# Attention phase: the TensorEngine's batch-load waits and the context-buffer release counts are restructured

A Trainium2 kernel in raw Bass, reviewed for correctness before it was run.

## The reference

~~~python
import numpy as np
import jax
import jax.numpy as jnp
def _softmax(x, axis=-1):
    return jax.nn.softmax(x, axis=axis)
def _gelu(x):
    return jax.nn.gelu(x, approximate=True)
def _silu(x):
    return jax.nn.silu(x)
def _sigmoid(x):
    return jax.nn.sigmoid(x)
def _layernorm(x, axis=-1, eps=1e-05):
    m = jnp.mean(x, axis=axis, keepdims=True)
    v = jnp.var(x, axis=axis, keepdims=True)
    return (x - m) / jnp.sqrt(v + eps)
def _scatter_add(tgt, idx, src, axis=0):
    return tgt.at[idx].add(src)
def _segment_sum(src, seg, n):
    return jax.ops.segment_sum(src, seg, n)
kernel_name = 'mk_adaln_d1_jaxref_r4_66d669'
def setup_inputs(seed: int=0):
    np.random.seed(seed)
    _w = jnp.asarray
    def _L0_attn_setup():
        import jax, jax.numpy as jnp
        import numpy as np
        H = 16
        E = 256
        D = E // H
        M = 256
        EPS = 1e-12
        key = jax.random.key(seed)
        ks = jax.random.split(key, 12)
        s = 0.02
        B, S = (8, 256)
        return {'hidden_states': jax.random.normal(ks[0], (B, S, E), jnp.float32), 'Wq': jax.random.normal(ks[1], (E, E), jnp.float32) * s, 'bq': jnp.zeros((E,), jnp.float32), 'Wk': jax.random.normal(ks[2], (E, E), jnp.float32) * s, 'bk': jnp.zeros((E,), jnp.float32), 'Wv': jax.random.normal(ks[3], (E, E), jnp.float32) * s, 'bv': jnp.zeros((E,), jnp.float32), 'dist_emb': jax.random.normal(ks[4], (2 * M - 1, D), jnp.float32) * s, 'Wo': jax.random.normal(ks[5], (E, E), jnp.float32) * s, 'bo': jnp.zeros((E,), jnp.float32), 'ln_gamma': jnp.ones((E,), jnp.float32), 'ln_beta': jnp.zeros((E,), jnp.float32)}
    _L0_attn_in = _L0_attn_setup()
    def _L0_ffn_setup():
        import jax, jax.numpy as jnp
        import numpy as np
        B, T, D_IN, D_OUT = (4, 512, 256, 256)
        N_EXPERTS, N_ACTIVE = (8, 2)
        key = jax.random.key(seed)
        k1, k2, k3, k4, k5 = jax.random.split(key, 5)
        s_in = 1.0 / np.sqrt(D_IN)
        x = jax.random.normal(k1, (B, T, D_IN), dtype=jnp.float32)
        w_router = jax.random.uniform(k2, (N_EXPERTS, D_IN), jnp.float32, -s_in, s_in)
        b_router = jax.random.uniform(k3, (N_EXPERTS,), jnp.float32, -s_in, s_in)
        w_experts = jax.random.uniform(k4, (N_EXPERTS, D_OUT, D_IN), jnp.float32, -s_in, s_in)
        b_experts = jax.random.uniform(k5, (N_EXPERTS, D_OUT), jnp.float32, -s_in, s_in)
        return {'x': x, 'w_router': w_router, 'b_router': b_router, 'w_experts': w_experts, 'b_experts': b_experts}
    _L0_ffn_in = _L0_ffn_setup()
    _L0_c = _w((lambda *s: np.random.randn(*s).astype(np.float32) * 0.05)(16, 256))
    _L0_wmod = _w((lambda *s: np.random.randn(*s).astype(np.float32) * 0.05)(256, 6 * 256) * 256 ** (-0.5))
    _d = {'L0_attn_hidden_states': _L0_attn_in['hidden_states'], 'L0_attn_Wq': _L0_attn_in['Wq'], 'L0_attn_bq': _L0_attn_in['bq'], 'L0_attn_Wk': _L0_attn_in['Wk'], 'L0_attn_bk': _L0_attn_in['bk'], 'L0_attn_Wv': _L0_attn_in['Wv'], 'L0_attn_bv': _L0_attn_in['bv'], 'L0_attn_dist_emb': _L0_attn_in['dist_emb'], 'L0_attn_Wo': _L0_attn_in['Wo'], 'L0_attn_bo': _L0_attn_in['bo'], 'L0_attn_ln_gamma': _L0_attn_in['ln_gamma'], 'L0_attn_ln_beta': _L0_attn_in['ln_beta'], 'L0_ffn_w_router': _L0_ffn_in['w_router'], 'L0_ffn_b_router': _L0_ffn_in['b_router'], 'L0_ffn_w_experts': _L0_ffn_in['w_experts'], 'L0_ffn_b_experts': _L0_ffn_in['b_experts'], 'L0_c': _L0_c, 'L0_wmod': _L0_wmod}
    _x0 = _d['L0_attn_hidden_states']
    _d['L0_attn_hidden_states'] = jax.random.normal(jax.random.fold_in(jax.random.key(seed), 1), (16, 512, 256), dtype=_x0.dtype)
    del _x0
    return _d
def reference(L0_attn_hidden_states, L0_attn_Wq, L0_attn_bq, L0_attn_Wk, L0_attn_bk, L0_attn_Wv, L0_attn_bv, L0_attn_dist_emb, L0_attn_Wo, L0_attn_bo, L0_attn_ln_gamma, L0_attn_ln_beta, L0_ffn_w_router, L0_ffn_b_router, L0_ffn_w_experts, L0_ffn_b_experts, L0_c, L0_wmod):
    def _L0_attn_ref(hidden_states, Wq, bq, Wk, bk, Wv, bv, dist_emb, Wo, bo, ln_gamma, ln_beta):
        import jax, jax.numpy as jnp
        import numpy as np
        H = 16
        E = 256
        D = E // H
        M = 256
        EPS = 1e-12
        B, S, _ = hidden_states.shape
        def heads(x):
            return x.reshape(B, S, H, D).transpose(0, 2, 1, 3)
        q = heads(hidden_states @ Wq + bq)
        k = heads(hidden_states @ Wk + bk)
        v = heads(hidden_states @ Wv + bv)
        scores = jnp.einsum('bhqd,bhkd->bhqk', q, k)
        pos_l = jnp.arange(S)[:, None]
        pos_r = jnp.arange(S)[None, :]
        dist_idx = pos_l - pos_r + M - 1
        pos_emb = dist_emb[dist_idx]
        rel_q = jnp.einsum('bhld,lrd->bhlr', q, pos_emb)
        rel_k = jnp.einsum('bhrd,lrd->bhlr', k, pos_emb)
        scores = (scores + rel_q + rel_k) / jnp.sqrt(jnp.asarray(D, scores.dtype))
        probs = jax.nn.softmax(scores, axis=-1)
        ctx = jnp.einsum('bhqk,bhkd->bhqd', probs, v)
        ctx = ctx.transpose(0, 2, 1, 3).reshape(B, S, E)
        h = ctx @ Wo + bo + hidden_states
        mu = jnp.mean(h, axis=-1, keepdims=True)
        var = jnp.mean(jnp.square(h - mu), axis=-1, keepdims=True)
        out = (h - mu) * jax.lax.rsqrt(var + EPS) * ln_gamma + ln_beta
        return out
    def _L0_ffn_ref(x, w_router, b_router, w_experts, b_experts):
        import jax, jax.numpy as jnp
        import numpy as np
        B, T, D_IN, D_OUT = (4, 512, 256, 256)
        N_EXPERTS, N_ACTIVE = (8, 2)
        gamma = jax.nn.softmax(jnp.einsum('btd,ed->bte', x, w_router) + b_router, axis=-1)
        _, expert_ids = jax.lax.top_k(gamma, N_ACTIVE)
        mask = (expert_ids[..., None] == jnp.arange(N_EXPERTS)).any(axis=-2)
        y_all = jnp.einsum('btd,eod->bteo', x, w_experts) + b_experts
        y = jnp.einsum('bte,bteo->bto', mask.astype(x.dtype), y_all)
        return y
    x = L0_attn_hidden_states
    mod = (_silu(L0_c) @ L0_wmod).reshape(L0_c.shape[0], 6, 1, -1)
    sa, ca, ga, sb, cb, gb = (mod[:, 0], mod[:, 1], mod[:, 2], mod[:, 3], mod[:, 4], mod[:, 5])
    ga = (2 * (ga >= 0) - 1) * jnp.maximum(jnp.abs(ga), 0.25)
    gb = (2 * (gb >= 0) - 1) * jnp.maximum(jnp.abs(gb), 0.25)
    h = _layernorm(x, axis=-1) * (1 + ca) + sa
    x = x + ga * _L0_attn_ref(h, L0_attn_Wq, L0_attn_bq, L0_attn_Wk, L0_attn_bk, L0_attn_Wv, L0_attn_bv, L0_attn_dist_emb, L0_attn_Wo, L0_attn_bo, L0_attn_ln_gamma, L0_attn_ln_beta)
    h = _layernorm(x, axis=-1) * (1 + cb) + sb
    x = x + gb * _L0_ffn_ref(h, L0_ffn_w_router, L0_ffn_b_router, L0_ffn_w_experts, L0_ffn_b_experts)
    return x
_drawn_inputs = setup_inputs
def setup_inputs(seed=0):
    import zlib
    import numpy as np
    out = dict(_drawn_inputs(seed))
    spreads = {'L0_attn_bq': (0.0, 0.8),
     'L0_attn_bk': (0.0, 2.0),
     'L0_attn_bv': (0.0, 0.38),
     'L0_attn_bo': (0.0, 0.308),
     'L0_attn_ln_gamma': (1.0, 0.2),
     'L0_attn_ln_beta': (0.0, 0.1)}
    factors = {'L0_attn_Wq': 8.0,
     'L0_attn_Wk': 8.0,
     'L0_attn_Wv': 7.136,
     'L0_attn_dist_emb': 8.0,
     'L0_attn_Wo': 3.45,
     'L0_ffn_b_experts': 4.674}
    for name, (base, spread) in spreads.items():
        noise = np.random.default_rng([zlib.crc32(name.encode()), seed]).standard_normal(out[name].shape)
        drawn = base * np.exp(spread * noise) if base else spread * noise
        out[name] = jnp.asarray(drawn.astype(out[name].dtype))
    for name, factor in factors.items():
        out[name] = (out[name] * factor).astype(out[name].dtype)
    return out
~~~

## The kernel before

This version passed the check below.

Parts that the change does not touch are left out, as marked.

~~~python
from contextlib import ExitStack
import concourse.bass as bass
from concourse import mybir
F32 = mybir.dt.float32
BF16 = mybir.dt.bfloat16
U32 = mybir.dt.uint32
ALU = mybir.AluOpType
ACT = mybir.ActivationFunctionType
P = 128
NB, S, E = 16, 512, 256
H = 16
D = E // H
M = 256
KC = E // P
TT = S // P
NE = 8
EPS_LN = 1e-5
EPS_ATTN = 1e-12
A_PARTS = (0, 1, 2, 0, 1, 0)
B_PARTS = (0, 0, 0, 1, 1, 2)
ROWS = len(A_PARTS) * D
SD = 3 * D
GB = P // H
NG = NB // GB
LW, RW = 64, 128
LC, RC = S // LW, S // RW
TAB = 2 * S
WIN = LW + RW
RPITCH = S * S + 1024
SA, CA1, GAG, GAB, SB, CB1, GB_ = range(7)
NMOD = 7
def later(engine, semaphore, value):
    if isinstance(value, int) and value <= 0:
        return
    engine.wait_ge(semaphore, value)
def rows_of(parts):
    runs, at = [], 0
    while at < len(parts):
        n = 1
        while at + n < len(parts) and parts[at + n] == parts[at] + n:
            n += 1
        runs.append((at * D, parts[at] * D, n * D))
        at += n
    return runs
A_RUNS, B_RUNS = rows_of(A_PARTS), rows_of(B_PARTS)
def modulation(nc, ins, mod_d, tab_d):
    ctx = ExitStack()
    with ctx:
        def sb(name, shape, dt=F32):
            return ctx.enter_context(nc.sbuf_tensor(name, shape, dt))
        def sem(name):
            return ctx.enter_context(nc.semaphore(name))
# ... lines 53 to 71 left out
        pm = ctx.enter_context(nc.psum_tensor("m_psum", [NB, 3, 512], F32))
# ... lines 73 to 76 left out
        mod_product = sem("m_mod_product")
        step = sem("m_step")
        t_step = sem("m_t_step")
        mod_done = sem("m_mod_done")
        table_done = sem("m_table_done")
        stored = sem("m_stored")
        with nc.Block() as block:
            @block.sync
            def _(sp):
# ... lines 86 to 109 left out
            def _(dve):
                done = [0, 0]
                def then(instruction):
                    done[0] += 1
                    instruction.then_inc(step, 1)
                    dve.wait_ge(step, done[0])
                def then_t(instruction):
                    done[1] += 1
# ... lines 118 to 155 left out
def projections(nc, ins, mod_d, h_d, qs_d, ks_d, qf_d, v_d, nb=NB):
    ctx = ExitStack()
    with ctx:
        def sb(name, shape, dt=F32):
            return ctx.enter_context(nc.sbuf_tensor(name, shape, dt))
        def ps(name, shape):
            return ctx.enter_context(nc.psum_tensor(name, shape, F32))
        def sem(name):
            return ctx.enter_context(nc.semaphore(name))
# ... lines 165 to 192 left out
        root_out = sem("a_root_out")
        step = sem("a_step")
        xn_done = sem("a_xn_done")
        h_step = sem("a_h_step")
# ... lines 197 to 212 left out
        with nc.Block() as block:
            @block.sync
            def _(sp):
# ... lines 216 to 243 left out
                for u in range(2):
                    load(1, u)
                    store(0, u)
                with sp.Fori(1, nb // 2 - 1) as pair:
                    for u in range(2):
                        load(pair + 1, u)
# ... lines 250 to 257 left out
            def _(pool):
# ... lines 259 to 272 left out
                for u in range(2):
                    modulate(0, u)
                with pool.Fori(1, nb // 2) as pair:
                    for u in range(2):
                        modulate(pair, u)
            @block.tensor
            def _(pe):
# ... lines 280 to 304 left out
                for u in range(2):
                    project(0, u)
                with pe.Fori(1, nb // 2) as pair:
                    for u in range(2):
                        project(pair, u)
            @block.scalar
            def _(act):
# ... lines 312 to 337 left out
                for u in range(2):
                    split(0, u)
                    take_root(1, u)
                with act.Fori(1, nb // 2 - 1) as pair:
                    for u in range(2):
                        split(pair, u)
# ... lines 344 to 347 left out
            def _(dve):
                dve.wait_ge(w_loaded, 96)
                NSTEP = 7
                def normalise(pair, u):
                    b = 2 * pair + u
                    count = [0]
                    def then(instruction):
                        count[0] += 1
                        instruction.then_inc(step, 1)
                        dve.wait_ge(step, NSTEP * b + count[0])
                    def root_of():
                        dve.wait_ge(root_out, b + 1)
# ... lines 360 to 394 left out
                for u in range(2):
                    split(0, u)
                    normalise(1, u)
                with dve.Fori(1, nb // 2 - 1) as pair:
                    for u in range(2):
                        split(pair, u)
# ... lines 401 to 403 left out
def distances(nc, tab_d, qs_d, ks_d, r_d, ng=NG):
    ctx = ExitStack()
    with ctx:
        def sb(name, shape, dt=F32):
            return ctx.enter_context(nc.sbuf_tensor(name, shape, dt))
        def sem(name):
            return ctx.enter_context(nc.semaphore(name))
        UNIT = 1024
        QL = UNIT // RW
        KR = UNIT // LW
        NU = LW * RW // UNIT
# ... lines 415 to 418 left out
        pq = [ctx.enter_context(nc.psum_tensor(f"d_pq{u}", [P, QL, RW], F32)) for u in range(2)]
        pk = [ctx.enter_context(nc.psum_tensor(f"d_pk{u}", [P, KR, LW], F32)) for u in range(2)]
# ... lines 421 to 430 left out
        RH = RC // 2
        LCP = LC // 2
        NHALF = ng * RH
        with nc.Block() as block:
            @block.gpsimd
            def _(pool):
                def load_k(half, v):
                    later(pool, k_units, NU * (16 * half - 1 + v) * bool(half) if isinstance(half, int) else NU * (16 * half - 1 + v))
                    for row, stored, rows in A_RUNS:
                        src = ks_d[half // RH, (half % RH) * 2 + v, :, stored:stored + rows, :, :]
# ... lines 441 to 451 left out
                def body(half, first):
                    for v in range(2):
                        load_k(half, v)
                    if first:
                        for u in range(2):
                            load_q(half, 0, u)
                        with pool.Fori(1, LCP) as lcp:
                            for u in range(2):
                                load_q(half, lcp, u)
                    else:
                        with pool.Fori(0, LCP) as lcp:
                            for u in range(2):
                                load_q(half, lcp, u)
                body(0, True)
                with pool.Fori(1, NHALF) as half:
                    body(half, False)
            @block.tensor
            def _(pe):
                def chunk(at, u, v):
                    i = 4 * at + 2 * u + v
                    pe.wait_ge(q_loaded[u], 16 * len(A_RUNS) * (at + 1))
                    pe.wait_ge(win_loaded[2 * u + v], 16 * (at + 1))
                    for n in range(NU):
                        if n % 2 == 0:
                            later(pe, q_even_out, NU // 2 * i + n // 2)
                        else:
                            later(pe, q_odd_out, NU // 2 * i + n // 2)
                        for a in range(QL):
                            l = n * QL + a
                            rhs = bass.AP(win[2 * u + v], l + RW - 1, [[WIN, ROWS], [-1, RW]])
                            last = nc.tensor.matmul(pq[n % 2][:, a, :], q[u][:, :, l], rhs, start=True, stop=True)
                        last.then_inc(q_units, 1)
                    pe.wait_ge(k_loaded[v], 16 * len(A_RUNS) * (at // LCP + 1))
                    for n in range(NU):
                        later(pe, k_added, NU * i + n - 1)
                        for a in range(KR):
                            c = n * KR + a
                            last = nc.tensor.matmul(pk[n % 2][:, a, :], k[v][:, :, c],
                                                    win[2 * u + v][:, RW - 1 - c:RW - 1 - c + LW], start=True, stop=True)
                        last.then_inc(k_units, 1)
                def pair(at):
                    for u in range(2):
                        for v in range(2):
                            chunk(at, u, v)
                pair(0)
                with pe.Fori(1, NHALF * LCP) as at:
                    pair(at)
            @block.scalar
            def _(act):
                def chunk(i4, j):
                    i = 4 * i4 + j
                    later(act, r_stored[j % 2], 16 * (2 * i4 + j // 2))
                    for n in range(0, NU, 2):
                        act.wait_ge(q_units, NU * i + n + 1)
                        nc.scalar.activation(r[j % 2][:, n * QL:(n + 1) * QL, :], pq[0][:], ACT.Copy).then_inc(q_even_out, 1)
                for j in range(4):
                    chunk(0, j)
                with act.Fori(1, NHALF * LCP) as i4:
                    for j in range(4):
                        chunk(i4, j)
            @block.vector
            def _(dve):
                def chunk(i4, j):
                    i = 4 * i4 + j
                    later(dve, r_stored[j % 2], 16 * (2 * i4 + j // 2))
                    for n in range(1, NU, 2):
                        dve.wait_ge(q_units, NU * i + n + 1)
                        nc.vector.tensor_copy(r[j % 2][:, n * QL:(n + 1) * QL, :], pq[1][:]).then_inc(q_odd_out, 1)
                    dve.wait_ge(q_even_out, NU // 2 * (i + 1))
                    dve.wait_ge(q_odd_out, NU // 2 * (i + 1))
                    for n in range(NU):
                        dve.wait_ge(k_units, NU * i + n + 1)
                        part = r[j % 2][:, :, n * KR:(n + 1) * KR]
                        nc.vector.tensor_tensor(part, pk[n % 2][:].rearrange("p r l -> p l r"), part, ALU.add
                                                ).then_inc(k_added, 1)
                for j in range(4):
                    chunk(0, j)
                with dve.Fori(1, NHALF * LCP) as i4:
                    for j in range(4):
                        chunk(i4, j)
            @block.sync
            def _(sp):
                for g in range(ng):
                    with sp.Fori(0, RH * LCP) as at:
                        i4 = at + g * RH * LCP
                        for u in range(2):
                            for v in range(2):
                                sp.wait_ge(k_added, NU * (4 * i4 + 2 * u + v + 1))
                                to = r_d[g][:, bass.ts(2 * (at % LCP) + u, LW), bass.ts((at // LCP) * 2 + v, RW)]
                                sp.dma_start(to, r[v][:]).then_inc(r_stored[v], 16)
                for v in range(2):
                    sp.wait_ge(r_stored[v], 16 * 2 * NHALF * LCP)
def attention(nc, qf_d, ks_d, v_d, r_d, ctx_d, nb=NB):
    ctx = ExitStack()
    with ctx:
        def sb(name, shape, dt=F32):
            return ctx.enter_context(nc.sbuf_tensor(name, shape, dt))
        def ps(name, shape):
            return ctx.enter_context(nc.psum_tensor(name, shape, F32))
        def sem(name):
            return ctx.enter_context(nc.semaphore(name))
        U = 4
        SLOTS = 2 * H
        NH = nb * H
        LAG = 6
        ident = sb("t_ident", [P, P])
        qa = sb("t_qa", [ROWS, 1, SLOTS, S], BF16)
        kb = sb("t_kb", [ROWS, RC, SLOTS, RW], BF16)
        vv = sb("t_v", [P, SLOTS, TT, D])
        cc = sb("t_ctx", [P, 2, TT, H, D])
        r = sb("t_r", [P, U, TT, S])
        neg = sb("t_neg", [P, TT, S])
        low = sb("t_low", [P, U, TT])
        e = sb("t_e", [P, U, TT, S])
        total = sb("t_total", [P, U, TT])
        inv = sb("t_inv", [P, U, TT])
        eT = sb("t_eT", [P, TT, TT, P])
        tiny = sb("t_tiny", [P, 8])
        p_s = [ps(f"t_ps{i}", [P, S]) for i in range(TT)]
        p_t = [ps(f"t_pt{i}", [P, TT, P]) for i in range(2)]
        p_c = [ps(f"t_pc{i}", [P, TT, D]) for i in range(2)]
        ident_zero = sem("t_ident_zero")
        ident_done = sem("t_ident_done")
        batch_loaded = [sem(f"t_batch_loaded{i}") for i in range(2)]
        BATCH = 16 * (len(A_RUNS) + len(B_RUNS) + 1)
        r_loaded = [sem(f"t_r_loaded{i}") for i in range(U * TT)]
        scored = sem("t_scored")
        added = sem("t_added")
        exped = sem("t_exped")
        turned = sem("t_turned")
        even_out = sem("t_even_out")
        odd_out = sem("t_odd_out")
        weighed = sem("t_weighed")
        inverted = sem("t_inverted")
        ctx_done = sem("t_ctx_done")
        ctx_stored = [sem(f"t_ctx_stored{i}") for i in range(2)]
        ctx_free = [sem(f"t_ctx_free{i}") for i in range(2)]
        with nc.Block() as block:
            @block.gpsimd
            def _(pool):
                nc.gpsimd.memset(ident[:], 0.0).then_inc(ident_zero, 1)
                pool.wait_ge(ident_zero, 1)
                nc.gpsimd.affine_select(out=ident[:], in_=ident[:], compare_op=ALU.not_equal, fill=1.0,
                                        base=0, pattern=[[-1, P]], channel_multiplier=1).then_inc(ident_done, 1)
                def load(pair, u):
                    b = 2 * pair + u
                    g, b8 = b // GB, b % GB
                    for tensor, src, runs in ((qa, qf_d, A_RUNS), (kb, ks_d, B_RUNS)):
                        for row, stored, rows in runs:
                            pool.dma_start(tensor[row:row + rows, :, u * H:(u + 1) * H, :].rearrange("r n h w -> r n (h w)"),
                                           src[g, :, b8, stored:stored + rows, :, :].rearrange("n r h w -> r n (h w)")
                                           ).then_inc(batch_loaded[u], 16)
                    pool.dma_start(vv[:, u * H:(u + 1) * H].rearrange("p h t d -> p (h t d)"),
                                   v_d[b].rearrange("p h t d -> p (h t d)")).then_inc(batch_loaded[u], 16)
                pool.sem_inc(ctx_free[1], 1)
                def free(pair, u):
                    pool.wait_ge(ctx_stored[u], 16 * (pair + 1))
                    pool.sem_inc(ctx_free[u], 1)
                def store(pair, u):
                    pool.wait_ge(ctx_done, H * (2 * pair + u + 1))
                    pool.dma_start(ctx_d[2 * pair + u], cc[:, u].rearrange("p t h d -> p t (h d)")
                                   ).then_inc(ctx_stored[u], 16)
                for u in range(2):
                    load(0, u)
                with pool.Fori(0, nb // 2 - 1) as pair:
                    for u in range(2):
                        store(pair, u)
                        load(pair + 1, u)
                        free(pair, u)
                for u in range(2):
                    store(nb // 2 - 1, u)
                    free(nb // 2 - 1, u)
            @block.sync
            def _(sp):
                def load(g, step, j):
                    for L in range(TT):
                        later(sp, added, TT * (U * (step - 1) + j) + L + 1)
                        sp.dma_start(r[:, j, L, :], r_d[g][U * step + j - g * P, L * P:(L + 1) * P, :]
                                     ).then_inc(r_loaded[j * TT + L], 16)
                for j in range(U):
                    load(0, 0, j)
                for g in range((NH + P - 1) // P):
                    with sp.Fori(max(1, g * P // U), min((g + 1) * P, NH) // U) as step:
                        for j in range(U):
                            load(g, step, j)
            @block.tensor
            def _(pe):
                pe.wait_ge(ident_done, 1)
                def score(n, j, L, slot):
                    later(pe, added, TT * (n - 1) + L + 1)
                    nc.tensor.matmul(p_s[L][:], qa[:, 0, slot, L * P:(L + 1) * P], kb[:, :, slot, :],
                                     start=True, stop=True).then_inc(scored, 1)
                def turn(n, j, L):
                    t = TT * n + L
                    pe.wait_ge(exped, t + 1)
                    later(pe, (even_out, odd_out)[L % 2], TT // 2 * n + L // 2)
                    for c in range(TT):
                        last = nc.tensor.transpose(p_t[L % 2][:, c, :], e[:, j, L, c * P:(c + 1) * P], ident[:])
                    last.then_inc(turned, 1)
                def weigh(n, j, L, slot):
                    pe.wait_ge((even_out, odd_out)[L % 2], TT // 2 * n + L // 2 + 1)
                    if L == 0:
                        later(pe, ctx_done, n - 1)
                    for c in range(TT):
                        last = nc.tensor.matmul(p_c[j % 2][:, L, :], eT[:, L, c, :], vv[:, slot, c, :],
                                                start=(c == 0), stop=(c == TT - 1))
                    last.then_inc(weighed, 1)
                def head(n, j, slot, live=True):
                    if live and j == 0:
                        if isinstance(n, int):
                            pe.wait_ge(batch_loaded[0], BATCH)
                        else:
                            pe.wait_ge(batch_loaded[0], BATCH * (n // (2 * H) + 1))
                            pe.wait_ge(batch_loaded[1], BATCH * ((n + H) // (2 * H)))
                    for L in range(TT):
                        if live:
                            score(n, j, L, slot(0))
                        if not isinstance(n, int) or 1 <= n <= NH:
                            turn(n - 1, (j - 1) % U, L)
                        back = 1 if L >= LAG - TT else 2
                        if not isinstance(n, int) or back <= n < NH + back:
                            weigh(n - back, (j - back) % U, (L - LAG) % TT, slot(back))
                for j in range(U):
                    head(j, j, lambda back, j=j: j - back)
                with pe.Fori(1, NH // U) as step:
                    for j in range(U):
                        head(U * step + j, j, lambda back, j=j: (U * step + j + SLOTS - back) % SLOTS)
                for j in range(2):
                    head(NH + j, j, lambda back, j=j: (NH + j - back) % SLOTS, live=False)
            @block.vector
            def _(dve):
                def add(n, j, L, loads):
                    t = TT * n + L
                    dve.wait_ge(scored, t + 1)
                    dve.wait_ge(r_loaded[j * TT + L], 16 * loads)
                    later(dve, exped, t - TT + 1)
                    nc.vector.memset(tiny[:, L:L + 1], 0.0)
                    nc.vector.tensor_tensor_reduce(out=neg[:, L, :], in0=p_s[L][:], in1=r[:, j, L, :], scale=-0.25,
                                                   scalar=3.0e38, op0=ALU.add, op1=ALU.min,
                                                   accum_out=low[:, j, L:L + 1]).then_inc(added, 1)
                def empty(n, L):
                    dve.wait_ge(turned, TT * n + L + 1)
                    later(dve, weighed, TT * (n - 1) + L + 1)
                    nc.vector.tensor_copy(eT[:, L], p_t[1][:]).then_inc(odd_out, 1)
                def normalise(n, j, slot, stored):
                    dve.wait_ge(weighed, TT * (n + 1))
                    nc.vector.reciprocal(inv[:, j, :], total[:, j, :]).then_inc(inverted, 1)
                    dve.wait_ge(inverted, n + 1)
                    stored()
                    nc.vector.tensor_tensor(cc[:, slot // H, :, slot % H, :], p_c[j % 2][:],
                                            inv[:, j, :].unsqueeze(2).to_broadcast([P, TT, D]),
                                            ALU.mult).then_inc(ctx_done, 1)
                def head(n, j, slot, loads, stored, live=True):
                    for L in range(TT):
                        if live:
                            add(n, j, L, loads)
                        if L % 2 and (not isinstance(n, int) or 1 <= n <= NH):
                            empty(n - 1, L)
                    if not isinstance(n, int) or n >= 2:
                        normalise(n - 2, (j - 2) % U, slot, stored)
                def none():
                    pass
                for j in range(U):
                    head(j, j, j - 2, 1, none)
                with dve.Fori(1, NH // U) as step:
                    for j in range(U):
                        n = U * step + j
                        def stored(n=n):
                            dve.wait_ge(ctx_free[0], (n - 2) // SLOTS)
                            dve.wait_ge(ctx_free[1], (n - 2 + H) // SLOTS)
                        head(n, j, (n + SLOTS - 2) % SLOTS, step + 1, stored)
                for j in range(2):
                    head(NH + j, j, (NH + j - 2) % SLOTS, 0, none, live=False)
            @block.scalar
            def _(act):
                def exp(n, j, L):
                    t = TT * n + L
                    act.wait_ge(added, t + 1)
                    later(act, turned, t - U * TT + 1)
                    if L == 0:
                        later(act, ctx_done, n - U + 1)
                    nc.scalar.activation(e[:, j, L, :], neg[:, L, :], ACT.Exp, bias=low[:, j, L:L + 1], scale=-1.0,
                                         accum_out=total[:, j, L:L + 1]).then_inc(exped, 1)
                def empty(n, L):
                    act.wait_ge(turned, TT * n + L + 1)
                    later(act, weighed, TT * (n - 1) + L + 1)
                    nc.scalar.activation(eT[:, L], p_t[0][:], ACT.Copy).then_inc(even_out, 1)
                def head(n, j, live=True):
                    for L in range(TT):
                        if live:
                            exp(n, j, L)
                        if L % 2 == 0 and (not isinstance(n, int) or 1 <= n <= NH):
                            empty(n - 1, L)
                for j in range(U):
                    head(j, j)
                with act.Fori(1, NH // U) as step:
                    for j in range(U):
                        head(U * step + j, j)
                head(NH, 0, live=False)
def experts(nc, ins, mod_d, h_d, ctx_d, out, nb=NB):
    ctx = ExitStack()
    with ctx:
        def sb(name, shape, dt=F32):
            return ctx.enter_context(nc.sbuf_tensor(name, shape, dt))
        def ps(name, shape):
            return ctx.enter_context(nc.psum_tensor(name, shape, F32))
        def sem(name):
            return ctx.enter_context(nc.semaphore(name))
        EP = NE // 2
        ident = sb("e_ident", [P, P])
        wo = sb("e_wo", [P, KC, E])
        bo = sb("e_bo", [P, E])
        wr = sb("e_wr", [P, KC, NE])
        br = sb("e_br", [P, NE])
        we = sb("e_we", [P, KC, NE * E])
        be = sb("e_be", [NE, E])
        number = sb("e_number", [P, NE])
        cx = sb("e_ctx", [P, 2, TT, E])
        h = sb("e_h", [P, 2, TT, E])
        x = sb("e_x", [P, 2, TT, E])
        md = sb("e_mod", [P, 2, 4, E])
        gb = sb("e_gb", [P, 2, E])
        cT = sb("e_cT", [P, KC, S])
        hb = sb("e_hb", [P, 2, TT, E])
        xb = sb("e_xb", [P, 2, TT, E])
        a = sb("e_a", [P, TT, E])
        st = sb("e_stats", [P, TT, 6])
        mv = sb("e_mv", [P, TT, 2])
        var = sb("e_var", [P, TT])
        root = sb("e_root", [P, TT])
        inv = sb("e_inv", [P, TT])
        tmp = sb("e_tmp", [P, TT])
        an = sb("e_an", [P, TT, E])
        x1 = sb("e_x1", [P, 2, TT, E])
        xn = sb("e_xn", [P, TT, E])
        h2 = sb("e_h2", [P, TT, E])
        h2T = sb("e_h2T", [P, 2, KC, S])
        lg = sb("e_logits", [P, TT, NE])
        best = sb("e_best", [P, TT, NE])
        at = sb("e_at", [P, TT, NE], U32)
        atf = sb("e_atf", [P, TT, NE])
        first = sb("e_first", [P, TT, NE])
        second = sb("e_second", [P, TT, NE])
        mask = sb("e_mask", [P, 2, TT, NE])
        mT = sb("e_maskT", [NE, TT, P])
        even = sb("e_even", [P, 2, TT, E])
        odd = sb("e_odd", [P, 2, TT, E])
        y = sb("e_y", [P, 2, TT, E])
        pT = ps("e_pT", [P, KC, S])
        pA = ps("e_pA", [P, TT, E])
        pX = [ps(f"e_pX{i}", [P, 2, E]) for i in range(EP)]
        pR = pT[:, 0, 0:TT * NE].rearrange("p (t e) -> p t e", t=TT)
        pM = pT[0:NE, 1, :].rearrange("e (t p) -> e t p", t=TT)
        ident_zero = sem("e_ident_zero")
        ident_done = sem("e_ident_done")
        w_loaded = sem("e_w_loaded")
        NW = 16 * 7
        ctx_loaded = [sem(f"e_ctx_loaded{u}") for u in range(2)]
        in_loaded = [sem(f"e_in_loaded{u}") for u in range(2)]
        gb_loaded = [sem(f"e_gb_loaded{u}") for u in range(2)]
        ctx_turned = sem("e_ctx_turned")
        cT_out = sem("e_cT_out")
        attn_done = sem("e_attn_done")
        sums_done = sem("e_sums_done")
        a_done = sem("e_a_done")
        step = sem("e_step")
        root_in = sem("e_root_in")
        root_out = sem("e_root_out")
        an_done = sem("e_an_done")
        x1_step = sem("e_x1_step")
        x1_done = sem("e_x1_done")
        xn_done = sem("e_xn_done")
        h2_step = sem("e_h2_step")
        h2_done = sem("e_h2_done")
        h2_turned = sem("e_h2_turned")
        h2T_out = sem("e_h2T_out")
        routed = sem("e_routed")
        r_step = sem("e_r_step")
        mask_done = sem("e_mask_done")
        mask_turned = sem("e_mask_turned")
        mT_out = sem("e_mT_out")
        bias_done = sem("e_bias_done")
        bias_out = sem("e_bias_out")
        x_unit = sem("e_x_unit")
        even_step = sem("e_even_step")
        odd_step = sem("e_odd_step")
        y_step = sem("e_y_step")
        y_done = sem("e_y_done")
        y_stored = [sem(f"e_y_stored{u}") for u in range(2)]
        x_v = ins["x"].rearrange("b (t p) e -> b p t e", p=P)
        h_v = h_d.rearrange("b (t p) e -> b p t e", p=P)
        out_v = out.rearrange("b (t p) e -> b p t e", p=P)
        def batches(engine, before, each, after):
            before()
            for u in range(2):
                each(0, u)
            with engine.Fori(1, nb // 2 - 1) as pair:
                for u in range(2):
                    each(pair, u)
            each(nb // 2 - 1, 0)
            after()
        with nc.Block() as block:
            @block.sync
            def _(sp):
                def load(pair, u):
                    b = 2 * pair + u
                    later(sp, ctx_turned, b - 1)
                    sp.dma_start(cx[:, u], ctx_d[b]).then_inc(ctx_loaded[u], 16)
                    later(sp, sums_done, 2 * (b - 1))
                    sp.dma_start(h[:, u], h_v[b]).then_inc(in_loaded[u], 16)
                    sp.dma_start(x[:, u], x_v[b]).then_inc(in_loaded[u], 16)
                    later(sp, h2_done, b - 1)
                    sp.dma_start(md[:, u], mod_d[b, GAG:CB1 + 1, :].partition_broadcast(P)).then_inc(in_loaded[u], 16)
                def load_gate(pair, u):
                    b = 2 * pair + u
                    later(sp, y_done, b - 1)
                    sp.dma_start(gb[:, u], mod_d[b, GB_, :].partition_broadcast(P)).then_inc(gb_loaded[u], 16)
                sp.dma_start(wo[:], ins["wo"].rearrange("(k p) n -> p k n", p=P)).then_inc(w_loaded, 16)
                sp.dma_start(bo[:], ins["bo"].partition_broadcast(P)).then_inc(w_loaded, 16)
                load(0, 0)
# ... lines 872 to 878 left out
                load_gate(0, 1)
                with sp.Fori(1, nb // 2) as pair:
                    for u in range(2):
                        load(pair, u)
                        load_gate(pair, u)
            @block.gpsimd
            def _(pool):
# ... lines 886 to 934 left out
                def each(pair, u):
                    nxt = (pair, 1) if u == 0 else (pair + 1, 0)
                    residual(*nxt)
                    modulate(*nxt)
                    if not isinstance(pair, int) or 2 * pair + u + 2 < nb:
                        sums(pair + 1, u)
                    finish(pair, u)
                batches(pool, before, each, lambda: finish(nb // 2 - 1, 1))
                for u in range(2):
                    pool.wait_ge(y_stored[u], 16 * (nb // 2))
            @block.tensor
            def _(pe):
# ... lines 947 to 1004 left out
                def each(pair, u):
                    nxt = (pair, 1) if u == 0 else (pair + 1, 0)
                    turn_ctx(*nxt)
                    expert(pair, u, 0)
# ... lines 1009 to 1020 left out
            def _(act):
                def prepare(pair, u):
# ... lines 1023 to 1037 left out
                    nc.scalar.activation(even[:, u], pA[:], ACT.Copy).then_inc(bias_out, 1)
                batches(act, lambda: prepare(0, 0),
                        lambda pair, u: prepare(*((pair, 1) if u == 0 else (pair + 1, 0))), lambda: None)
            @block.vector
            def _(dve):
                NSTEP = 7
# ... lines 1044 to 1047 left out
                def normalise(src, dst, eps, b, i, free):
                    count = [0]
                    def then(instruction):
                        count[0] += 1
                        instruction.then_inc(step, 1)
                        dve.wait_ge(step, NSTEP * (2 * b + i) + count[0])
                    def root_of():
                        dve.wait_ge(root_out, 2 * b + i + 1)
# ... lines 1056 to 1070 left out
                def attn_norm(pair, u):
# ... lines 1072 to 1076 left out
                    dve.wait_ge(a_done, b + 1)
                    normalise(a, an, EPS_ATTN, b, 0, lambda: later(dve, x1_step, b)).then_inc(an_done, 1)
                def x1_norm(pair, u):
                    b = 2 * pair + u
                    dve.wait_ge(x1_done, b + 1)
                    dve.wait_ge(an_done, b + 1)
                    normalise(x1[:, u], xn, EPS_LN, b, 1, lambda: later(dve, h2_step, b)).then_inc(xn_done, 1)
                def route(pair, u):
                    b = 2 * pair + u
# ... lines 1086 to 1104 left out
                    then(nc.vector.tensor_tensor(mask[:, u], first[:], second[:], ALU.add))
                    dve.sem_inc(mask_done, 1)
                def combine(pair, u, t):
                    b = 2 * pair + u
# ... lines 1109 to 1111 left out
                    for n in range(EP):
# ... lines 1113 to 1119 left out
                        if n:
                            dve.wait_ge(odd_step, unit)
                            nc.vector.scalar_tensor_tensor(odd[:, u, t, :], pX[n][:, 1, :], m[:, 2 * n + 1:2 * n + 2],
                                                           odd[:, u, t, :], ALU.mult, ALU.add).then_inc(odd_step, 1)
                        else:
                            nc.vector.tensor_scalar(odd[:, u, t, :], pX[n][:, 1, :], m[:, 1:2], None, ALU.mult
                                                    ).then_inc(odd_step, 1)
# ... lines 1127 to 1130 left out
                def each(pair, u):
                    nxt = (pair, 1) if u == 0 else (pair + 1, 0)
                    combine(pair, u, 0)
                    attn_norm(*nxt)
# ... lines 1135 to 1143 left out
def program(nc, ins, out):
    def scratch(name, shape, dt=F32):
        return nc.dram_tensor(name, shape, dt, kind="Internal").ap()
# ... lines 1147 to 1161 left out
def kernel(**inputs):
    import numpy as np
    import concourse.bacc as bacc
    from concourse.bass_utils import run_bass_kernel_spmd
    a = {n: np.asarray(v) for n, v in inputs.items()}
# ... lines 1167 to 1181 left out
    for name, array in arrays.items():
        array = np.ascontiguousarray(array)
        maps["in_" + name] = array
        ins[name] = nc.dram_tensor("in_" + name, array.shape, mybir.dt.from_np(array.dtype), kind="ExternalInput").ap()
    out = nc.dram_tensor("out_x", (NB, S, E), F32, kind="ExternalOutput").ap()
# ... lines 1187 to 1189 left out
~~~

## The change

The change removes register-computed semaphore waits whose value is zero on the early trips of the attention loops. On the TensorEngine, the first batch's heads run after one constant wait and in a short loop without batch waits. A second loop, starting at the second batch, then waits once per step for both load semaphores. For the context buffer, both release counts start one higher, and the VectorEngine's waits rise by the same amount, so every computed wait is positive and the protocol is otherwise unchanged.

~~~diff
--- before.py
+++ after.py
@@ -602,9 +602,10 @@
                                            src[g, :, b8, stored:stored + rows, :, :].rearrange("n r h w -> r n (h w)")
                                            ).then_inc(batch_loaded[u], 16)
                     pool.dma_start(vv[:, u * H:(u + 1) * H].rearrange("p h t d -> p (h t d)"),
                                    v_d[b].rearrange("p h t d -> p (h t d)")).then_inc(batch_loaded[u], 16)
-                pool.sem_inc(ctx_free[1], 1)
+                pool.sem_inc(ctx_free[0], 1)
+                pool.sem_inc(ctx_free[1], 2)
                 def free(pair, u):
                     pool.wait_ge(ctx_stored[u], 16 * (pair + 1))
                     pool.sem_inc(ctx_free[u], 1)
                 def store(pair, u):
@@ -656,27 +657,28 @@
                         last = nc.tensor.matmul(p_c[j % 2][:, L, :], eT[:, L, c, :], vv[:, slot, c, :],
                                                 start=(c == 0), stop=(c == TT - 1))
                     last.then_inc(weighed, 1)
                 def head(n, j, slot, live=True):
-                    if live and j == 0:
-                        if isinstance(n, int):
-                            pe.wait_ge(batch_loaded[0], BATCH)
-                        else:
-                            pe.wait_ge(batch_loaded[0], BATCH * (n // (2 * H) + 1))
-                            pe.wait_ge(batch_loaded[1], BATCH * ((n + H) // (2 * H)))
                     for L in range(TT):
                         if live:
                             score(n, j, L, slot(0))
                         if not isinstance(n, int) or 1 <= n <= NH:
                             turn(n - 1, (j - 1) % U, L)
                         back = 1 if L >= LAG - TT else 2
                         if not isinstance(n, int) or back <= n < NH + back:
                             weigh(n - back, (j - back) % U, (L - LAG) % TT, slot(back))
+                def heads(step):
+                    for j in range(U):
+                        head(U * step + j, j, lambda back, j=j: (U * step + j + SLOTS - back) % SLOTS)
+                pe.wait_ge(batch_loaded[0], BATCH)
                 for j in range(U):
                     head(j, j, lambda back, j=j: j - back)
-                with pe.Fori(1, NH // U) as step:
-                    for j in range(U):
-                        head(U * step + j, j, lambda back, j=j: (U * step + j + SLOTS - back) % SLOTS)
+                with pe.Fori(1, H // U) as step:
+                    heads(step)
+                with pe.Fori(H // U, NH // U) as step:
+                    pe.wait_ge(batch_loaded[0], BATCH * (step // (SLOTS // U) + 1))
+                    pe.wait_ge(batch_loaded[1], BATCH * ((step + H // U) // (SLOTS // U)))
+                    heads(step)
                 for j in range(2):
                     head(NH + j, j, lambda back, j=j: (NH + j - back) % SLOTS, live=False)
             @block.vector
             def _(dve):
@@ -716,10 +718,10 @@
                 with dve.Fori(1, NH // U) as step:
                     for j in range(U):
                         n = U * step + j
                         def stored(n=n):
-                            dve.wait_ge(ctx_free[0], (n - 2) // SLOTS)
-                            dve.wait_ge(ctx_free[1], (n - 2 + H) // SLOTS)
+                            dve.wait_ge(ctx_free[0], (n - 2) // SLOTS + 1)
+                            dve.wait_ge(ctx_free[1], (n - 2 + H) // SLOTS + 1)
                         head(n, j, (n + SLOTS - 2) % SLOTS, step + 1, stored)
                 for j in range(2):
                     head(NH + j, j, (NH + j - 2) % SLOTS, 0, none, live=False)
             @block.scalar
~~~

## The check

The check is the build for the chip, then a run in the instruction-level simulator with its race detector on. The run must end, and the outputs must be finite and agree with the reference within bounds. The ways it can end:

A. it passes
B. a data race: two accesses to the same memory (SBUF, PSUM or DRAM) that nothing orders, a PSUM bank conflict among them
C. a semaphore race: a wait that different increments can meet, or an increment or clear that is not ordered with a wait and can change what the wait sees
D. deadlock or hang: instructions wait on each other for ever, whether the build finds the cycle, the simulator stops, or the run times out
E. NaN or inf turns up in an output or on the way
F. wrong values: finite, but they differ from the reference by more than the check allows
G. a read of memory that was never written or still holds another tile's data, or an access out of bounds
H. the build refuses the kernel: no space, an operand or instruction that the hardware rules do not allow, or a check of the builder such as low-precision accumulation
I. the chip stops the program with an error

## The review, before the run

Constants: `H = 16`, `U = 4`, `SLOTS = 32`, `NH = 256`. `A_RUNS` has 3 runs and `B_RUNS` has 4, so `BATCH = 16 * 8 = 128`.

**Release of `cc` (`ctx_free`), the place that deserves the least trust.** VectorE writes `cc[:, u]`, the Pool queue's DMA reads it, and `free` signals after `ctx_stored[u]`. Let m = n - 2 be the head that `normalise` writes.
- For u = 0 the wait is m // 32 + 1. It is 1 for m in 2..31, met by the initial increment. It is 2 for m in 32..63, which needs `free(0, 0)` and so the completed store of batch 0.
- For u = 1 the wait is (m + 16) // 32 + 1. It is 1 for m < 16 and 2 for m in 16..47, both met by the initial `pool.sem_inc(ctx_free[1], 2)`. It is 3 for m in 48..79, and batch 3 begins at m = 48, so it needs `free(0, 1)`.
- In the last trip n reaches 255, so m = 253. The waits are 8 and 9, and the increments through pair 6 give 1 + 7 = 8 and 2 + 7 = 9. The final `free` calls are not needed by any wait.

Both sides moved by exactly one, so each wait is met by the same `free` as before.

The increment of 2 takes the semaphore from 0 to 2. A `wait_ge` of 1 is met by that one increment, and every increment of `ctx_free` comes from the Pool queue in program order. No second engine can meet the wait. The Trainium skill's page "Trainium Kernel Development and Optimization" says compute semaphores step by 1. Here the step is an explicit amount on a standalone `sem_inc`, not an instruction's completion update, so a builder refusal is only a small risk.

The new waits for 1 cannot hang. Both initial increments precede the first `load`, behind only `ident_zero`, which Pool's own memset raises.

**Batch loads (`batch_loaded`).** Pool DMAs write `qa`, `kb` and `vv`; the TensorEngine reads them.
- `pe.wait_ge(batch_loaded[0], BATCH)` precedes heads 0..3. The loop `pe.Fori(1, H // U)` covers steps 1..3, heads 4..15. All of these use batch 0 slots, already covered by that wait on the same engine.
- Step 4 begins head 16: waits are 128 and 128 * (8 // 8) = 128, so batch 1 is present.
- Step 8 begins head 32: waits are 256 and 128. Step 12 begins head 48: 256 and 256. Step 63: 1024 and 1024.
- Each u gets eight loads, one before the Pool loop and seven in it, so 8 * 128 = 1024 is reached exactly.
- The old forms `n // (2 * H)` and `(n + H) // (2 * H)` with n = 4 * step equal the new `step // 8` and `(step + 4) // 8`. Dropped waits were either zero or repeats of 128.

**Deadlock.** At step 8 the TensorEngine needs `load(1, 0)`, which follows `store(0, 0)` and `ctx_done >= 16`. By then it has issued all work for heads well past 15, so VectorE can reach that count. Later batches repeat this margin.

**Reuse of `qa`, `kb`, `vv`.** `load(pair + 1, u)` still follows `store`'s wait on `ctx_done`. That implies all weighing of the batch is finished, and its scoring came earlier. The order is unchanged.

**Loop split.** The two ranges 1..3 and 4..63 cover the old 1..63 once each. `heads(step)` binds `step` as a parameter, so the slot lambda uses the current loop's value. `n` is a register expression in both loops, so the `isinstance(n, int)` branches choose as before. The slot formula is unchanged, including `back` reaching into the previous step.

**Tail.** The two `live=False` heads need no load wait. VectorE's tail heads 254 and 255 write batch 15, whose buffer was already acquired in the loop.

**PSUM and numerics.** `p_s`, `p_t` and `p_c` keep their `added`, `even_out`/`odd_out` and `ctx_done` guards. No arithmetic, dtype, shape or tile changed, and no new unwritten read appears.

**Concurrent increments.** `free(0, 0)` may fire while VectorE still waits for the older value. The earlier version had the same pattern one lower, and it passed.

Chances: A 94%, B 1%, C 2%, D 1%, E 0.3%, F 0.5%, G 0.2%, H 0.8%, I 0.2%.

Forecast: A.

## The result

The version passed the check.

## Which parts matter

Each of these was run through the same check:

- the change without its part at lines 606 to 606 (from `pool.sem_inc(ctx_free[1], 1)`) of the kernel before: deadlocked ("DeadlockException: Deadlock detected! / simulate(): machine quiescent with 13 timeline(s) still parked — deadlock: /   core 0 I-4818: parked on DeviceAcquire { device: Engine { engine: PE, component: WAIT_STAGE }, role: OTHER, parts: DeviceParts { mask: 65535, mode: 0 } }")
- the change without its part at lines 660 to 665 (from `if live and j == 0:`) of the kernel before: passed the check
- the change without its part at lines 720 to 721 (from `dve.wait_ge(ctx_free[0], (n - 2) // SLOTS)`) of the kernel before: passed the check

## Why

**Release of `cc`.** VectorE writes `cc[:, slot // H, ...]` in `normalise`. The Pool queue's `store` reads it, and `free` signals once `ctx_stored[u]` shows the store complete. With m = n - 2, the wait on `ctx_free[0]` is m // 32 + 1 and the wait on `ctx_free[1]` is (m + 16) // 32 + 1.

The initial increments are now 1 and 2, where they were 0 and 1. Waits and increments both rose by one, so m = 32 still needs `free(0, 0)` and m = 48 still needs `free(0, 1)`. At m = 253 the waits are 8 and 9, and seven trips of the Pool loop give 1 + 7 = 8 and 2 + 7 = 9.

**The slip that a run shows.** With the old line `pool.sem_inc(ctx_free[1], 1)` under the new waits, the run deadlocked. The initial values are then 0 and 1.
- VectorE's opening heads 0 to 3 pass `none` and normalise only m = 0 and 1, so `ctx_done` is 2. In the first loop trip, n = 4 and m = 2, it reaches `dve.wait_ge(ctx_free[0], (n - 2) // SLOTS + 1)`, which asks for 1.
- Pool's first `store(0, 0)` comes before `free(0, 0)` in its code. It stands at `pool.wait_ge(ctx_done, H * (2 * pair + u + 1))`, which asks for 16.
- VectorE therefore waits for an increment behind Pool's wait, and Pool waits for heads behind VectorE's wait.

The printed entry, one of 13 parked timelines, is on the TensorEngine. Once VectorE stops, the TensorEngine and ScalarE run out of work, so this fits a downstream wait. The message alone does not name the cycle.

**The opposite slip.** With the new increments and the old waits, the run passed. Each `ctx_free` wait that stands for a store is then one release too weak: m = 32 needs only the initial 1. The code shows another chain. `load(pair + 1, u)` follows `store(pair, u)` on the Pool queue, and the TensorEngine waits for that load before it scores the new batch. VectorE's `normalise` waits on `weighed`, which follows that scoring.

The Trainium skill's page "DMA: Bandwidth & Descriptors" says that on the Pool path all 16 engines post a completion increment. It also says each increment lands only after that engine's earlier writes. By that reading the load's full count would cover the earlier store. The same page says, though, that the ordering an author has is the DMA's own completion semaphore and that placing two DMAs on one queue is no substitute, so `ctx_free`, which follows `ctx_stored`, is still the guard to keep. Whether the race detector passed the run for this reason is not shown.

**Batch loads.** `pe.wait_ge(batch_loaded[0], BATCH)` precedes heads 0 to 3 and, in the engine's order, heads 4 to 15, which use only batch 0's slots. Step 4 begins head 16 and waits for 128 and 128. Step 8 waits for 256 and 128, and step 12 for 256 and 256. Step 63 waits for 1024 on each, which is eight loads of 128. Starting the second loop's waits after head 16 would leave batch 1's slots unguarded; not run.

With the old guard kept in `head`, the run passed. For steps 4 and up its values equal the new ones. For steps 1 to 3 it adds 128 and 0, which are already met.

**Loop split.** Steps 1 to 3 and 4 to 63 cover the old 1 to 63 once each, and `heads(step)` takes the current loop's register.

**Not settled.** The kernel before passed with computed waits of zero, and so did both later partial runs. The check therefore shows no need to remove them. The split loop and its new waits were not left out in any run.

## On a chip

The Trainium skill's page "Trainium Kernel Development and Optimization" says compute semaphores step by 1, while `pool.sem_inc(ctx_free[1], 2)` is a standalone step of 2. The build and the simulator accepted it, and nothing shown runs it on a chip. Nothing shown says either how a chip treats a register-computed wait of zero.

## The review in hindsight

The forecast was right. The deciding step was to tabulate `ctx_free` on both sides and conclude "Both sides moved by exactly one, so each wait is met by the same `free` as before."

The remark that "Both initial increments precede the first `load`" closed the hang that the run without the new increments then showed. The review also named this semaphore as the place that deserves the least trust, and it is where the only failing partial run lies.

One limit remains. The review treats `ctx_free` as what keeps batch 2 out of `cc[:, 0]` until batch 0 is stored. It does not follow the other chain, from `store` to the next `load` on the Pool queue, through `batch_loaded`, to the TensorEngine and `weighed`. The order of issue in that chain was readable in the code; that the load's count covers the earlier store's completion is not, and rests on the reading above. Following it could have prepared the reader for the run with one-lower waits to pass. The forecast did not depend on it.

The batch-load table at steps 4, 8, 12 and 63, and the equality of the old and new quotients, hold as written.

## What to carry to other kernels

When the base of a credit semaphore moves, check that the initial increments and every wait move by the same amount. Then work out the first wait that the initial credit alone must meet: waits raised without the credit deadlocked here. The opposite mismatch, credit raised without the waits, passed the check, so a pass does not prove that a release wait is tight. Count the value by hand, and look for a second chain that may be doing the ordering. Such a chain can explain a pass, but by the page "DMA: Bandwidth & Descriptors" placing two DMAs on one queue is no substitute for the wait on the first one's completion.
